# A change to a kernel

A Trainium2 kernel in raw Bass. Each change is traced through the code before it is run; then its result is given, and at the end why.

## The inputs

From the reference program:

~~~python
kernel_name = 'mk_recurrent_d2_jaxref_r8_7e1c09'
~~~

The reference program's inputs, by name, type and shape:

~~~text
L0_attn_x: float32 [8, 512, 128]
L0_attn_wq: float32 [128, 128]
L0_attn_wk: float32 [128, 128]
L0_attn_wv: float32 [128, 128]
L0_attn_wo: float32 [128, 128]
L0_ffn_positions: int32 [128]
L0_ffn_theta: float32 [32]
L0_ffn_gamma1: float32 [128]
L0_ffn_gamma2: float32 [128]
L0_ffn_q_w: float32 [128, 1024]
L0_ffn_q_b: float32 [1024]
L0_ffn_k_w: float32 [128, 1024]
L0_ffn_k_b: float32 [1024]
L0_ffn_v_w: float32 [128, 1024]
L0_ffn_v_b: float32 [1024]
L0_ffn_o_w: float32 [1024, 128]
L0_ffn_o_b: float32 [128]
L0_ffn_router_w: float32 [128, 31]
L0_ffn_router_b: float32 [31]
L0_ffn_sh_w1: float32 [128, 128]
L0_ffn_sh_b1: float32 [128]
L0_ffn_sh_w2: float32 [128, 128]
L0_ffn_sh_b2: float32 [128]
L0_ffn_re_w1: float32 [31, 128, 128]
L0_ffn_re_b1: float32 [31, 128]
L0_ffn_re_w2: float32 [31, 128, 128]
L0_ffn_re_b2: float32 [31, 128]
L1_attn_q_w: float32 [128, 128]
L1_attn_k_w: float32 [128, 128]
L1_attn_v_w: float32 [128, 128]
L1_attn_b_w: float32 [4, 128]
L1_attn_q_cw: float32 [128, 4]
L1_attn_k_cw: float32 [128, 4]
L1_attn_v_cw: float32 [128, 4]
L1_attn_fir_short_w: float32 [4, 32, 5]
L1_attn_fir_long_w: float32 [4, 32, 64]
L1_attn_mlp1_w: float32 [128, 144]
L1_attn_mlp1_b: float32 [128]
L1_attn_mlp2_w: float32 [4, 128]
L1_attn_mlp2_b: float32 [4]
L1_attn_logit_temp: float32 [1]
L1_attn_conv_res_logit: float32 [4]
L1_attn_norm_w: float32 [32]
L1_attn_o_w: float32 [128, 128]
L1_ffn_gate_W: float32 [8, 128]
L1_ffn_W_gate: float32 [8, 512, 128]
L1_ffn_W_up: float32 [8, 512, 128]
L1_ffn_W_down: float32 [8, 128, 512]
~~~

## The kernel

This version passes the check below. Parts that the changes do not touch are left out, as marked.

~~~python
from contextlib import ExitStack
import concourse.bass as bass
from concourse import mybir
import numpy as np
F32 = mybir.dt.float32
BF16 = mybir.dt.bfloat16
ALU = mybir.AluOpType
ACT = mybir.ActivationFunctionType
AX = mybir.AxisListType
P = 128
B, S = 8, 512
NB = S // P
NT = B * NB
NEG = -1.0e30
LN_EPS = 1e-5
H0, D0 = 16, 8
GROUPS_Q = (0, 0, 1, 1, 0, 2)
GROUPS_K = (0, 1, 0, 1, 2, 0)
R0 = len(GROUPS_Q) * D0
H1, D1 = 16, 64
NPAIR = H1 // 2
WCOLS = 2 * P + 4
# ... lines 23 to 28 stand in the diff
        self.eng, self.sem, self.n = eng, sem, 0
    def restart(self):
        self.eng.sem_clear(self.sem)
        self.n = 0
    def __call__(self, ins):
        self.n += 1
        ins.then_inc(self.sem, 1)
        self.eng.wait_ge(self.sem, self.n)
class Signals:
    def __init__(self, nc, ctx, prefix):
        self.nc, self.prefix, self.handles = nc, prefix, []
        ctx.callback(self.close)
    def __call__(self, name):
        self.handles.append(self.nc.alloc_semaphore(self.prefix + name))
# ... lines 43 to 46 left out
def after(eng, sem, count):
    if not isinstance(count, int) or count > 0:
        eng.wait_ge(sem, count)
def bc(ap, n, axis=1):
    u = ap.unsqueeze(axis)
    shape = list(u.shape)
    shape[axis] = n
    return u.to_broadcast(shape)
def prepare(nc, d, st):
    with ExitStack() as ctx:
        sb = lambda name, shape, dt=F32: ctx.enter_context(nc.sbuf_tensor("p_" + name, shape, dt))
        ps = [ctx.enter_context(nc.psum_tensor(f"prep_ps{i}", [P, 512], F32)) for i in range(7)]
        sem = Signals(nc, ctx, "p_")
# ... lines 60 to 83 left out
        parts = [sb(f"parts{i}", [P, 3, S], BF16) for i in range(2)]
        theta = sb("theta", [P, 1])
        sign = sb("sign", [P, 1])
        pos = sb("pos", [P, S])
        ang = sb("ang", [P, S])
# ... lines 89 to 94 stand in the diff
        ms_ready, rms_ready, xf_ready, acc_ready = sem("ms_ready"), sem("rms_ready"), sem("xf_ready"), sem("acc_ready")
        xnT_done, xfT_done, xnT_ready, xfT_ready = sem("xnT_done"), sem("xfT_done"), sem("xnT_ready"), sem("xfT_ready")
        qk_done, v_done, v_ready = sem("qk_done"), sem("v_done"), sem("v_ready")
        prod_ready, rot_ready, high_ready, rest_ready = sem("prod_ready"), sem("rot_ready"), sem("high_ready"), sem("rest_ready")
# ... lines 99 to 105 stand in the diff
                             (st["ident"][:, :], d["ident"]), (st["maskf"][:, 0, :], d["mask_q"]),
                             (st["maskf"][:, 1, :], d["mask_k"]), (theta[:, :], d["theta"]),
                             (sign[:, :], d["sign"]), (st["self"][:, :, :], d["sel"]),
                             (gamma[:, :], d["gamma1"].partition_broadcast(P)),
# ... lines 110 to 115 stand in the diff
                sp.wait_ge(xfT_ready, b + 1)
                sp.dma_start(d["xfT"][b, :, :], xfT[:, :]).then_inc(xfT_stored, 16)
                for i in range(2):
                    sp.wait_ge(low_ready, 2 * b + i + 1)
                    sp.dma_start(d["parts"][i, b, :, :, :].rearrange("t p s -> p t s"),
                                 parts[i][:, :, :]).then_inc(stores, 16)
            load(0, 0)
            load(1, 1)
            with sp.Fori(0, B // 2 - 1) as i:
                for s in range(2):
                    b = i * 2 + s
                    sp.wait_ge(xn_ready, b + 1)
                    load(b + 2, s)
                    store(b)
            store(B - 2)
            store(B - 1)
            sp.wait_ge(stores, 32 * B)
            sp.wait_ge(xfT_stored, 16 * B)
        @block.vector
        def _(v):
# ... lines 136 to 142 stand in the diff
            step(nc.vector.tensor_scalar(ang[:, :], pos[:, :], theta[:, 0:1], None, ALU.mult))
            step(nc.vector.tensor_scalar(turns[:, :], ang[:, :], float(1 / (2 * np.pi)), None, ALU.mult))
            step(nc.vector.tensor_scalar(turns[:, :], turns[:, :], 12582912.0, None, ALU.add))
            step(nc.vector.tensor_scalar(turns[:, :], turns[:, :], 12582912.0, None, ALU.subtract))
            c1 = 6.28125
# ... lines 148 to 158 left out
            step(nc.vector.tensor_tensor(red[:, :], red[:, :], over[:, :], ALU.subtract))
# ... lines 160 to 162 left out
            def norm(b, s):
# ... lines 164 to 173 left out
                step(nc.vector.reciprocal(rstd[:, :], sd[:, :]))
                v.wait_ge(xnT_done, b)
                v.wait_ge(ssq_ready, b)
                for t in range(NB):
                    last = nc.vector.tensor_scalar(xn[:, t, :], xs[s][:, t, :], mv[:, t, 0:1], rstd[:, t:t + 1],
                                                   ALU.subtract, ALU.mult)
# ... lines 180 to 183 left out
                step(nc.vector.reciprocal(rrms[:, :], rms[:, :]))
# ... lines 185 to 191 left out
                nc.vector.tensor_tensor(st["acc"][:, bass.ds(b * NB, NB), :], xf[:, :, :], bc(ob[:, :], NB), ALU.add)\
# ... lines 193 to 208 left out
        def _(g):
            with g.Fori(0, B) as b:
                for i in range(2):
                    g.wait_ge(prod_ready, 2 * b + i + 1)
                    nc.gpsimd.tensor_tensor(rot[i][:, :], t1[i][:, :], t2[i][:, :], ALU.add).then_inc(rot_ready, 1)
                    g.wait_ge(high_ready, 2 * b + i + 1)
                    nc.gpsimd.tensor_tensor(rest[i][:, :], rot[i][:, :], parts[i][:, 0, :], ALU.subtract)\
                        .then_inc(rest_ready, 1)
                    g.wait_ge(mid_ready, 2 * b + i + 1)
                    nc.gpsimd.tensor_tensor(parts[i][:, 2, :], rest[i][:, :], parts[i][:, 1, :], ALU.subtract)\
                        .then_inc(low_ready, 1)
        @block.scalar
        def _(a):
# ... lines 222 to 233 left out
            def copies(b):
                a.wait_ge(xnT_done, b + 1)
                a.wait_ge(v_done, b)
                nc.scalar.copy(xnT[:, :], ps[0][:, :]).then_inc(xnT_ready, 1)
                a.wait_ge(xfT_done, b + 1)
                a.wait_ge(xfT_stored, 16 * b)
                nc.scalar.copy(xfT[:, :], ps[1][:, :]).then_inc(xfT_ready, 1)
                a.wait_ge(v_done, b + 1)
                nc.scalar.copy(st["v0"][:, bass.ds(b * NB, NB), :, 0:D0],
                               ps[6][:, :].rearrange("p (t h e) -> p t h e", t=NB, h=H0)).then_inc(v_ready, 1)
            def split(b):
                a.wait_ge(stores, 32 * b)
                for i in range(2):
                    a.wait_ge(rot_ready, 2 * b + i + 1)
                    nc.scalar.copy(parts[i][:, 0, :], rot[i][:, :]).then_inc(high_ready, 1)
                    a.wait_ge(rest_ready, 2 * b + i + 1)
                    nc.scalar.copy(parts[i][:, 1, :], rest[i][:, :]).then_inc(mid_ready, 1)
            roots(0)
            copies(0)
            with a.Fori(1, B) as b:
                roots(b)
                split(b - 1)
                copies(b)
            split(B - 1)
        @block.tensor
        def _(pe):
            pe.wait_ge(consts_in, 16 * n_consts)
            with pe.Fori(0, B) as b:
                pe.wait_ge(xn_ready, b + 1)
                pe.wait_ge(xnT_ready, b)
                for t in range(NB):
                    last = nc.tensor.transpose(ps[0][:, t * P:(t + 1) * P], xn[:, t, :], st["ident"][:, :])
# ... lines 266 to 275 left out
                    last = nc.tensor.matmul(ps[6][:, t * P:(t + 1) * P], xnT[:, t * P:(t + 1) * P],
                                            w0[:, 4 * P:5 * P], start=True, stop=True)
                last.then_inc(v_done, 1)
                pe.wait_ge(xf_ready, b + 1)
                pe.wait_ge(xfT_ready, b)
# ... lines 281 to 497 stand in the diff
    n_pairs = NPAIR * B
    steps = 3 * n_pairs
    BLOCKS = (((3, 0),), ((2, 0), (0, 3 * P)), ((1, 0),))
    with ExitStack() as ctx:
        sb = lambda name, shape, dt=F32: ctx.enter_context(nc.sbuf_tensor("a1_" + name, shape, dt))
        ps = lambda name, shape: ctx.enter_context(nc.psum_tensor("a1_" + name, shape, F32))
        sem = Signals(nc, ctx, "a1_")
        two = lambda name, shape, dt=F32: [sb(f"{name}{i}", shape, dt) for i in range(2)]
        s_ps = [ps(f"s_ps{i}", [P, 2, 512]) for i in range(2)]
        pt_ps = ps("pt_ps", [P, 2, 512])
        X, Y = ps("x_ps", [P, 512]), ps("y_ps", [P, 512])
# ... lines 509 to 511 left out
        xT = two("xT", [P, S])
        tables = [[sb("cosq", [P, S]), sb("sinq", [P, S])], [st["cos1"], st["sin1"]]]
        qT, kT = two("qT", [P, S]), two("kT", [P, S])
        sw, t1, t2 = two("sw", [P, S]), two("t1", [P, S]), two("t2", [P, S])
        v_ = two("v", [P, NB, 4 * P])
        p = [sb(f"p{i}", [P, 2, 512]) for i in range(4)]
        nmax, den, rden = ([sb(f"{name}{i}", [P, 4]) for i in range(4)] for name in ("nmax", "den", "rden"))
        e = two("e", [P, 2, NB, S])
        cx = sb("cx", [P, NPAIR, S])
        oT = sb("oT", [P, S])
# ... lines 522 to 525 left out
        s_done, max_ready, exp_done, rden_ready = sem("s_done"), sem("max_ready"), sem("exp_done"), sem("rden_ready")
        p_ready, pT_done, e_ready = sem("p_ready"), sem("pT_done"), sem("e_ready")
        ctx_done, cx_ready, o_done, oT_ready = sem("ctx_done"), sem("cx_ready"), sem("o_done"), sem("oT_ready")
        y_done, acc_ready = sem("y_done"), sem("acc_ready")
        block = ctx.enter_context(nc.Block())
        halves = [slice(h * D1, (h + 1) * D1) for h in range(2)]
# ... lines 532 to 548 left out
        def _(pe):
            def project(n, c):
# ... lines 551 to 563 left out
                nc.tensor.matmul(X[:, :], w[:, k, c * P:(c + 1) * P], xT[b % 2][:, :], start=True, stop=True)\
                    .then_inc(qk_done, 1)
            def project_v(i):
# ... lines 567 to 576 left out
                nc.tensor.matmul(X[:, :], xT[b % 2][:, t * P:(t + 1) * P], wv[:, half * 512:(half + 1) * 512],
                                 start=True, stop=True).then_inc(vp_done, 1)
            def scores(g):
                n, out = g // 3, s_ps[g % 2]
                s = n % 2
                pe.wait_ge(rot_ready, 2 * n + 2)
                after(pe, exp_done, g - 1)
                for at, (i, c) in enumerate(BLOCKS[g % 3]):
                    for h, hh in enumerate(halves):
                        nc.tensor.matmul(out[:, h, c:c + width(i)], qT[s][hh, i * P:(i + 1) * P], kT[s][hh, 0:width(i)],
                                         start=(at == 0), stop=False, skip_group_check=True)
                for i, c in BLOCKS[g % 3]:
                    for h in range(2):
                        last = nc.tensor.matmul(out[:, h, c + i * P:c + width(i)], st["identb"][:, :], st["maskb"][:, 0, :],
                                                start=False, stop=True, skip_group_check=True)
                last.then_inc(s_done, 1)
            def transposes(g):
                pe.wait_ge(p_ready, g + 1)
                after(pe, e_ready, g)
                for i, c in BLOCKS[g % 3]:
                    for h in range(2):
                        for j in range(i + 1):
                            at = slice(c + j * P, c + (j + 1) * P)
                            last = nc.tensor.transpose(pt_ps[:, h, at], p[g % 4][:, h, at], st["ident"][:, :])
                last.then_inc(pT_done, 1)
            def values(n):
                k, s = n % NPAIR, (n // 4) % 2
                pe.wait_ge(e_ready, 3 * n + 3)
                pe.wait_ge(v_ready, NB * (n // 4) + NB)
                after(pe, cx_ready, n)
                if k == 0:
                    after(pe, acc_ready, n // NPAIR)
                for j in range(NB):
                    for h, hh in enumerate(halves):
                        at = (n % 4) * P + h * D1
                        last = nc.tensor.matmul(Y[hh, j * P:S], v_[s][:, j, at:at + D1], e[n % 2][:, h, j, j * P:S],
                                                start=(j == 0), stop=(j == NB - 1), skip_group_check=True)
                last.then_inc(ctx_done, 1)
# ... lines 615 to 620 left out
            def by_token(b):
                pe.wait_ge(oT_ready, b + 1)
                for t in range(NB):
                    last = nc.tensor.transpose(Y[:, t * P:(t + 1) * P], oT[:, t * P:(t + 1) * P], st["ident"][:, :])
                last.then_inc(y_done, 1)
# ... lines 626 to 655 left out
        def _(v):
# ... lines 657 to 660 left out
            def rotate(n, c):
# ... lines 662 to 664 left out
                nc.vector.stream_shuffle(sw[c][:, :], X[:, :], [i ^ 1 for i in range(32)]).then_inc(sw_ready, 1)
# ... lines 666 to 671 left out
            def maxima(g):
                v.wait_ge(s_done, g + 1)
                for at, (i, c) in enumerate(BLOCKS[g % 3]):
                    last = nc.vector.tensor_reduce(nmax[g % 4][:, 2 * at:2 * at + 2], s_ps[g % 2][:, :, c:c + width(i)],
                                                   AX.X, ALU.max, negate=True)
                last.then_inc(max_ready, 1)
            def reciprocals(g):
                v.wait_ge(exp_done, g + 1)
                cols = 2 * len(BLOCKS[g % 3])
                nc.vector.reciprocal(rden[g % 4][:, 0:cols], den[g % 4][:, 0:cols]).then_inc(rden_ready, 1)
            def biased(n):
# ... lines 683 to 686 left out
                nc.vector.tensor_scalar(cx[:, k, :], Y[:, :], wo[:, k, P:P + 1], None, ALU.add).then_inc(cx_ready, 1)
            def add(b):
                v.wait_ge(y_done, b + 1)
                at = st["acc"][:, b * NB:(b + 1) * NB, :]
                nc.vector.tensor_tensor(at, at, Y[:, :].rearrange("p (t d) -> p t d", d=P), ALU.add).then_inc(acc_ready, 1)
# ... lines 692 to 715 left out
        def _(gp):
            def rotated(n, c):
                gp.wait_ge(prod_ready, 2 * n + c + 1)
                after(gp, s_done, 3 * (n - 1))
                dst = (qT, kT)[c][n % 2]
                nc.gpsimd.tensor_tensor(dst[:, :], t1[c][:, :], t2[c][:, :], ALU.add).then_inc(rot_ready, 1)
            def scale(g):
                gp.wait_ge(rden_ready, g + 1)
                for at, (i, c) in enumerate(BLOCKS[g % 3]):
                    for h in range(2):
                        piece = p[g % 4][:, h, c:c + width(i)]
# ... lines 727 to 741 left out
        def _(a):
            def exps(g):
                a.wait_ge(max_ready, g + 1)
                after(a, pT_done, g - 3)
                after(a, rden_ready, g - 3)
                for at, (i, c) in enumerate(BLOCKS[g % 3]):
                    for h in range(2):
                        col = slice(2 * at + h, 2 * at + h + 1)
                        last = nc.scalar.activation(p[g % 4][:, h, c:c + width(i)], s_ps[g % 2][:, h, c:c + width(i)], ACT.Exp,
                                                    bias=nmax[g % 4][:, col], accum_out=den[g % 4][:, col])
                last.then_inc(exp_done, 1)
            def keep(g):
# ... lines 754 to 759 left out
                last.then_inc(e_ready, 1)
            def copy_v(i):
                group, t = i // NB, i % NB
                a.wait_ge(vp_done, i + 1)
                after(a, ctx_done, 4 * (group - 1))
                nc.scalar.copy(v_[group % 2][:, t, :], X[:, :]).then_inc(v_ready, 1)
            def copy_o(b):
                a.wait_ge(o_done, b + 1)
                after(a, y_done, b)
                nc.scalar.copy(oT[:, :], Y[:, :]).then_inc(oT_ready, 1)
# ... lines 770 to 782 left out
def route(nc, d, st):
    G = 2 * NB
    rounds = NT // G
    with ExitStack() as ctx:
        sb = lambda name, shape, dt=F32: ctx.enter_context(nc.sbuf_tensor("r_" + name, shape, dt))
        sem = Signals(nc, ctx, "r_")
        psb = lambda name: ctx.enter_context(nc.psum_tensor("r_" + name, [P, 512], F32))
# ... lines 790 to 800 left out
        top, den, rden, vmax, kmax = (sb(n, [P, G]) for n in ("top", "den", "rden", "vmax", "kmax"))
# ... lines 802 to 806 left out
        consts_in, stores, dve = sem("consts_in"), sem("stores"), sem("dve_steps")
# ... lines 808 to 812 left out
        def _(sp):
            for dst, src in ((gamma[:, :], d["gamma2"].partition_broadcast(P)), (wr[:, :], d["router_w"]),
                             (rb[:, :], d["router_b"].partition_broadcast(P)), (down[:, :], d["down"].partition_broadcast(P))):
                sp.dma_start(dst, src).then_inc(consts_in, 16)
# ... lines 817 to 823 left out
            sp.wait_ge(stores, 48 * rounds)
        @block.vector
        def _(v):
            step = Chain(v, dve)
            v.wait_ge(consts_in, 64)
            with v.Fori(0, rounds) as b:
                step.restart()
                at = st["acc"][:, bass.ds(b * G, G), :]
# ... lines 832 to 848 left out
                nc.vector.tensor_tensor(lg[:, :, :], lg[:, :, :], bc(top[:, :], NE, 2), ALU.subtract).then_inc(lg_ready, 1)
# ... lines 850 to 872 left out
                nc.vector.tensor_tensor(lo, rest[:, :, :], mid, ALU.subtract).then_inc(gates_ready, 1)
        @block.scalar
        def _(a):
            with a.Fori(0, rounds) as b:
# ... lines 877 to 889 left out
                nc.scalar.activation(ex[:, :, :], lg[:, :, :], ACT.Exp).then_inc(ex_ready, 1)
# ... lines 891 to 896 left out
        def _(pe):
            pe.wait_ge(consts_in, 64)
# ... lines 899 to 902 left out
                    last = nc.tensor.transpose(bank(anT_ps, t), an[:, t, :], st["ident"][:, :])
# ... lines 904 to 913 left out
                    nc.tensor.transpose(g3_ps[0:3 * NE, 64 * t:64 * t + 64].bitcast(BF16), g3[:, t, :], st["identb"][:, :])
                    last = nc.tensor.transpose(bank(gT_ps, t)[0:NE, :], gates[:, t, :], st["ident"][:, :])
                last.then_inc(gT_done, 1)
def experts(nc, d, st):
    n_exp = NE + 1
    per = 2 * n_exp
    SLOTS = 4
    with ExitStack() as ctx:
        sb = lambda name, shape, dt=F32: ctx.enter_context(nc.sbuf_tensor("x_" + name, shape, dt))
        sem = Signals(nc, ctx, "x_")
        psb = lambda name: ctx.enter_context(nc.psum_tensor("x_" + name, [P, 512], F32))
        two = lambda name, shape, dt=F32: [sb(f"{name}{i}", shape, dt) for i in range(2)]
        h_ps, g_ps, y_ps = ([psb(f"{n}{i}") for i in range(2)] for n in ("h_ps", "g_ps", "y_ps"))
        w = [sb(f"w{c}", [P, 2 * P + 1]) for c in range(SLOTS)]
        b2 = sb("b2", [NE, P])
# ... lines 929 to 938 left out
        consts_in, stores = sem("consts_in"), sem("stores")
# ... lines 940 to 942 left out
        used = [sem(f"used{c}") for c in range(SLOTS)]
# ... lines 944 to 949 left out
        def rounds(eng, unit, head=None, tail=None):
# ... lines 951 to 962 left out
        def wait_used_before(eng, r, i, c, q):
            if c:
                eng.wait_ge(used[c - 1], r * (2 * turns) + i * 2 + (q + 1))
            else:
                eng.wait_ge(used[SLOTS - 1], r * (2 * turns) + i * 2 + (q - 1))
        @block.sync
        def _(sp):
            for dst, src in ((b2[:, :], d["b2"]), (sh_b2[:, :], d["sh_b2"]),
                             (self_[:, :, :], d["sel_e"])):
                sp.dma_start(dst, src).then_inc(consts_in, 16)
            with sp.Fori(0, B // 2) as r:
                sp.wait_ge(y_ready, r * 2)
                for q in range(2):
                    for dst, name in ((anT, "anT"), (g3T, "g3T"), (gT, "gT")):
                        sp.dma_start(dst[q][:, :], d[name][r * 2 + q, :, :]).then_inc(seq_in[q], 16)
# ... lines 978 to 1051 left out
def join0(nc, d, st):
    with ExitStack() as ctx:
        sb = lambda name, shape, dt=F32: ctx.enter_context(nc.sbuf_tensor("j_" + name, shape, dt))
        sem = Signals(nc, ctx, "j_")
        psb = lambda name: ctx.enter_context(nc.psum_tensor("j_" + name, [P, 512], F32))
        y_ps, cT_ps, s_ps, hT_ps = psb("y_ps"), psb("cT_ps"), psb("s_ps"), psb("hT_ps")
# ... lines 1058 to 1065 left out
        y_done, cT_done, s_done, hT_done = sem("y_done"), sem("cT_done"), sem("s_done"), sem("hT_done")
# ... lines 1067 to 1082 left out
                nc.gpsimd.tensor_copy(cs[:, :, :], st["ctx0"][:, bass.ds(b * NB, NB), :]).then_inc(cs_ready, 1)
# ... lines 1084 to 1090 left out
                    last = nc.tensor.transpose(y_ps[:, k * P:(k + 1) * P], yT[:, k * P:(k + 1) * P], st["ident"][:, :])
# ... lines 1092 to 1095 left out
                    last = nc.tensor.transpose(cT_ps[:, k * P:(k + 1) * P], cs[:, k, :], st["ident"][:, :])
# ... lines 1097 to 1106 left out
                    last = nc.tensor.transpose(hT_ps[:, k * P:(k + 1) * P], hs[:, k, :], st["ident"][:, :])
                last.then_inc(hT_done, 1)
        @block.vector
        def _(v):
            step = Chain(v, dve)
            with v.Fori(0, B) as b:
                step.restart()
                at = st["acc"][:, bass.ds(b * NB, NB), :]
# ... lines 1115 to 1154 left out
def project1(nc, d, st):
    with ExitStack() as ctx:
        sb = lambda name, shape, dt=F32: ctx.enter_context(nc.sbuf_tensor("q_" + name, shape, dt))
        sem = Signals(nc, ctx, "q_")
        ps = [ctx.enter_context(nc.psum_tensor(f"q_ps{i}", [P, 512], F32)) for i in range(8)]
# ... lines 1160 to 1176 left out
        consts_in, stores, dve = sem("consts_in"), sem("stores"), sem("dve_steps")
# ... lines 1178 to 1184 left out
        sg_ready, zero = sem("sg_ready"), sem("zero")
# ... lines 1186 to 1217 left out
        def _(pe):
            pe.wait_ge(consts_in, 64)
            with pe.Fori(0, B) as b:
# ... lines 1221 to 1239 left out
                    last = nc.tensor.transpose(ps[7][:, t * P:(t + 1) * P], shT[:, t * P:(t + 1) * P], st["ident"][:, :])
# ... lines 1241 to 1245 left out
                        last = nc.tensor.transpose(ps[4 + i][:, t * P:(t + 1) * P], src[:, t, :], st["ident"][:, :])
# ... lines 1247 to 1249 left out
                for h in range(HL):
                    hh = slice(h * CH, (h + 1) * CH)
# ... lines 1252 to 1256 left out
        def _(v):
# ... lines 1258 to 1260 left out
            with v.Fori(0, B) as b:
# ... lines 1262 to 1295 left out
                heads = lambda ap: ap.rearrange("p (g e) -> p g e", e=CH)
# ... lines 1297 to 1339 left out
def filter_and_solve(nc, d, st):
    per = 8
    n = P // per
    with ExitStack() as ctx:
        sb = lambda name, shape, dt=F32: ctx.enter_context(nc.sbuf_tensor("l_" + name, shape, dt))
        sem = Signals(nc, ctx, "l_")
        ps = [ctx.enter_context(nc.psum_tensor(f"l_ps{i}", [P, 512], F32)) for i in range(2)]
# ... lines 1347 to 1349 left out
        piece = lambda ap, i: ap[:, i * 4:(i + 1) * 4, :].rearrange("p t c -> p (t c)")
# ... lines 1351 to 1372 left out
        def _(pe):
# ... lines 1374 to 1380 left out
            with pe.Fori(0, n // 2) as i:
                for s in range(2):
                    pe.wait_ge(band_in[s], i * 16 + 16)
                    pe.wait_ge(ready, i * 2)
                    for k in range(per):
                        c = i * (2 * per) + (s * per + k)
                        out = ps[s][:, k * NT:(k + 1) * NT]
                        nc.tensor.matmul(out, band[s][:, k, 0:P], tiles[:, :, 1:NB + 1, c], start=True, stop=False,
                                         skip_group_check=True)
# ... lines 1390 to 1416 left out
def scan(nc, d, st):
    with ExitStack() as ctx:
        sb = lambda name, shape, dt=F32: ctx.enter_context(nc.sbuf_tensor("c_" + name, shape, dt))
        sem = Signals(nc, ctx, "c_")
        ps = [ctx.enter_context(nc.psum_tensor(f"c_ps{i}", [P, 512], F32)) for i in range(8)]
# ... lines 1422 to 1426 left out
        at = sb("at", [P, HL, B, P])
# ... lines 1428 to 1431 left out
        consts_in, zero = sem("consts_in"), sem("zero")
# ... lines 1433 to 1462 left out
        def _(pe):
            pe.wait_ge(zero, 1)
            def clear(banks):
                for bank in banks:
                    nc.tensor.matmul(bank[:, :], zeros[0:1, 0:P], zeros[0:1, :], start=True, stop=False,
                                     skip_group_check=True)
# ... lines 1469 to 1568 left out
def gate1(nc, d, st):
    G = NB * HL
    with ExitStack() as ctx:
        sb = lambda name, shape, dt=F32: ctx.enter_context(nc.sbuf_tensor("g_" + name, shape, dt))
        sem = Signals(nc, ctx, "g_")
        ps = [ctx.enter_context(nc.psum_tensor(f"g_ps{i}", [P, 512], F32)) for i in range(8)]
# ... lines 1575 to 1577 left out
        b1 = sb("b1", [P, 1])
        b2 = sb("b2", [P, 4])
# ... lines 1580 to 1589 left out
        top, den, rden, rs = (sb(n, [P, G]) for n in ("top", "den", "rden", "rs"))
        mix, o, on, osq = (sb(n, [P, S]) for n in ("mix", "o", "on", "osq"))
        rt = sb("rt", [P, G])
        oT = sb("oT", [P, S])
        consts_in, zero, dve, act = sem("consts_in"), sem("zero"), sem("dve_steps"), sem("act_steps")
# ... lines 1595 to 1598 left out
        o_ready, osq_ready, ms_ready, rt_ready, on_ready = (sem(n) for n in ("o_ready", "osq_ready", "ms_ready", "rt_ready", "on_ready"))
        oT_done, oT_ready, y_done, y_ready = (sem(n) for n in ("oT_done", "oT_ready", "y_done", "y_ready"))
# ... lines 1601 to 1774 left out
                    last = nc.tensor.transpose(ps[5][:, t * P:(t + 1) * P], on[:, t * P:(t + 1) * P], st["ident"][:, :])
# ... lines 1776 to 1785 left out
def sinkhorn(nc, d, st):
    FOLD = 5
    with ExitStack() as ctx:
        sb = lambda name, shape, dt=F32: ctx.enter_context(nc.sbuf_tensor("k_" + name, shape, dt))
        sem = Signals(nc, ctx, "k_")
        lg_ps, t_ps, m_ps, s_ps = (ctx.enter_context(nc.psum_tensor("k_" + n, [P, 512], F32))
# ... lines 1792 to 1802 left out
        consts_in, lg_done, zero, dve = sem("consts_in"), sem("lg_done"), sem("zero"), sem("dve_steps")
# ... lines 1804 to 1822 left out
                nc.tensor.transpose(t_ps[0:NE2, 0:P], cm[:, :], st["ident"][:, :]).then_inc(cmT_done, 1)
                pe.wait_ge(topb_ready, i + 1)
                nc.tensor.matmul(m_ps[:, 0:NE2], topb[:, :], st["ident"][0:NE2, 0:NE2], start=True, stop=True)\
# ... lines 1826 to 1906 left out
def experts1(nc, d, st):
    F = DF // P
    with ExitStack() as ctx:
        sb = lambda name, shape, dt=F32: ctx.enter_context(nc.sbuf_tensor("f_" + name, shape, dt))
        sem = Signals(nc, ctx, "f_")
        bank = lambda n: ctx.enter_context(nc.psum_tensor("f_" + n, [P, 512], F32))
        g_ps, u_ps, y_ps = ([bank(f"{n}{i}") for i in range(2)] for n in ("g", "u", "y"))
# ... lines 1914 to 2028 left out
        sb = lambda name, shape, dt=F32, c=ctx: c.enter_context(nc.sbuf_tensor(name, shape, dt))
        st = state(nc, ctx)
# ... lines 2031 to 2033 left out
            st["ctx0"] = sb("ctx0", [P, NT, P], F32, c1)
            with ExitStack() as c2:
                st["v0"] = sb("v0", [P, NT, H0, D0 + 1], F32, c2)
# ... lines 2037 to 2107 left out
    same = (q // CH) == (k // CH)
# ... lines 2109 to 2112 left out
    blocks = [mlp1[:, :P].T]
# ... lines 2114 to 2155 left out
~~~

## The check

Each version is built for the chip and then run in the instruction-level simulator with its race detector on. The run must end, and the outputs must be finite and agree with the reference within bounds. A version can fail by a data race, a semaphore race, a deadlock, NaN or inf, wrong values, a read of memory that it has not written, or a refusal by the build. The simulator fills memory that was never written with NaN and refuses most reads of bytes that still belong to an earlier tile. The race detector takes semaphore waits and drains, with what follows from them, as order. Queue order serves between TensorE's matmuls and transposes, except in the row-tile case below; on another engine it does not order a compute instruction's write after an earlier compute instruction's read, whatever the distance. It also counts as data races, when nothing orders them, two engines on one PSUM bank and 32-partition quadrant, reads included; two matmuls from different row tiles of one tiling mode into one bank and quadrant; and two Pool instructions in which different Q7 cores both read or both write the same 16 partitions, the cores being counted from each operand's start partition. A wait on an engine's compute instruction covers its earlier compute instructions. Most reads of SBUF or PSUM bytes last written under another tensor's name are refused, padding included.

## Change 1, to the kernel above

~~~diff
--- before.py
+++ after.py
@@ -23,6 +23,7 @@
 NE, TOPK = 31, 3
 HL, CH, KC, KF, KL = 4, 32, 4, 5, 64
 NE2, DF, TOPK2, SINKHORN, SK_EPS = 8, 512, 2, 20, 0.05
+HALVES = (slice(0, P // 2), slice(P // 2, P))
 WIDTHS = [P * (i + 1) for i in range(NB)]
 class Chain:
     def __init__(self, eng, sem):
@@ -89,6 +90,7 @@
         turns = sb("turns", [P, S])
         red = sb("red", [P, S])
         over = sb("over", [P, S])
+        halves = sb("halves", [P, 3, 2, P])
         xfT_stored = sem("xfT_stored")
         consts_in, x_in = sem("consts_in"), [sem("x_in0"), sem("x_in1")]
         var_ready, sd_ready, xn_ready, ssq_ready = sem("var_ready"), sem("sd_ready"), sem("xn_ready"), sem("ssq_ready")
@@ -99,7 +101,7 @@
         mid_ready, low_ready, stores = sem("mid_ready"), sem("low_ready"), sem("stores")
         red_ready, sin_ready, dve, masks_ready = sem("red_ready"), sem("sin_ready"), sem("dve_steps"), sem("masks_ready")
         block = ctx.enter_context(nc.Block())
-        n_consts = 12
+        n_consts = 12 + 6
         @block.sync
         def _(sp):
             for dst, src in ((w0[:, :], d["w0"]), (c0[:, :], d["cos0"]), (s0[:, :], d["sin0"]),
@@ -110,6 +112,9 @@
                              (ob[:, :], d["o_b"].partition_broadcast(P)),
                              (pos[:, :], d["pos"].partition_broadcast(P))):
                 sp.dma_start(dst, src).then_inc(consts_in, 16)
+            for i, name in enumerate(("ident", "mask_q", "mask_k")):
+                for rows in HALVES:
+                    sp.dma_start(halves[rows, i, :, :], d[name].rearrange("(z r) c -> r z c", z=2)).then_inc(consts_in, 16)
             def load(b, s):
                 sp.dma_start(xs[s][:, :, :], d["x"][b, :, :].rearrange("(t p) d -> p t d", p=P)).then_inc(x_in[s], 16)
             def store(b):
@@ -136,7 +141,7 @@
             step = Chain(v, dve)
             v.wait_ge(consts_in, 16 * n_consts)
             for dst, src in ((st["identb"][:, :], st["ident"][:, :]), (st["maskb"][:, :, :], st["maskf"][:, :, :]),
-                             (st["selb"][:, :, :], st["self"][:, :, :])):
+                             (st["selb"][:, :, :], st["self"][:, :, :]), (st["halfb"][:, :, :, :], halves[:, :, :, :])):
                 last = nc.vector.tensor_copy(dst, src)
             last.then_inc(masks_ready, 1)
             step(nc.vector.memset(st["v0"][:, :, :, :], 1.0))
@@ -281,217 +286,252 @@
                 for t in range(NB):
                     last = nc.tensor.transpose(ps[1][:, t * P:(t + 1) * P], xf[:, t, :], st["ident"][:, :])
                 last.then_inc(xfT_done, 1)
-class Regions:
-    def __init__(self, nc, ctx, name):
-        self.banks = [ctx.enter_context(nc.psum_tensor(f"{name}{i}", [P, 512], F32)) for i in range(8)]
-    def scores(self, r, i):
-        b0, b1, b2 = self.banks[3 * r:3 * r + 3]
-        return (b1[:, 384:512], b2[:, 0:256], b1[:, 0:384], b0[:, :])[i]
-    def shift_rows(self, r):
-        return self.banks[3 * r + 2][0:2, 256:512].bitcast(BF16)
-    def whole(self, r):
-        b0, b1, b2 = self.banks[3 * r:3 * r + 3]
-        return b0[:, :], b1[:, :], b2[:, 0:256]
-E_AT = [0, 512, 1024, 512 + 384]
-def e_cols(j, i):
-    at = E_AT[j] + (i - j) * P
-    return slice(at, at + P)
+E_AT = [0, 640, 1024, 512]
 def attn0(nc, d, st):
-    n_heads = B * H0
-    per = 8
-    n_quads, rounds = n_heads // 4, n_heads // per
+    n_pairs = B * H0 // 2
+    per_seq = H0 // 2
     scale = float(1.0 / np.sqrt(np.float32(D0)))
+    Q_STEPS = (((3, 0),), ((2, 0), (0, 3 * P)), ((1, 0),))
+    K_STEPS = (((0, 0),), ((3, 0), (1, P)), ((2, 0),))
+    E_STEP = (0, 512, 1024)
+    STEP_WIDTH = (512, 512, 256)
+    SHIFT = 32
+    ROWS = 6 * D0 + 2
+    ahead = 2
+    order = [("q", g) for g in range(3 * ahead)]
+    for g in range(3 * n_pairs):
+        if g + 3 * ahead < 3 * n_pairs:
+            order.append(("q", g + 3 * ahead))
+        order.append(("k", g))
+    place = {step: i for i, step in enumerate(order)}
     with ExitStack() as ctx:
         sb = lambda name, shape, dt=F32: ctx.enter_context(nc.sbuf_tensor("a0_" + name, shape, dt))
+        ps = lambda name, shape, dt=F32: ctx.enter_context(nc.psum_tensor("a0_" + name, shape, dt))
         sem = Signals(nc, ctx, "a0_")
-        rg = Regions(nc, ctx, "a0_ps")
-        oT_ps, o_ps = rg.banks[6:8]
-        qs = sb("qs", [P, 2, H0, S], BF16)
-        ks = sb("ks", [P, 2, H0, S], BF16)
-        shift = [sb(f"shift{i}", [P, NB]) for i in range(2)]
-        shift2 = [sb(f"shift2{i}", [P, NB, 2], BF16) for i in range(2)]
-        rows = [sb(f"rows{i}", [2, 512], BF16) for i in range(2)]
-        e = [sb(f"e{i}", [P, 1280]) for i in range(per)]
+        ring = [ps(f"s_ps{i}", [P, 2, 512]) for i in range(3)]
+        rows_ps = ps("rows_ps", [P, 2, 512], BF16)
+        Y = ps("y_ps", [P, 512])
+        qs = sb("qs", [P, 2, per_seq, S], BF16)
+        ks = sb("ks", [P, 2, per_seq, S], BF16)
+        shift = [sb(f"shift{i}", [P, NB, 2]) for i in range(2)]
+        shift2 = [sb(f"shift2{i}", [P, NB, 3 * SHIFT + 2], BF16) for i in range(2)]
+        e = [sb(f"e{i}", [P, 2, 1280]) for i in range(4)]
         vq = [sb(f"vq{i}", [P, NB, 4, 32]) for i in range(2)]
         oT = [sb(f"oT{i}", [P, S]) for i in range(2)]
         rden = [sb(f"rden{i}", [P, NB, 4]) for i in range(2)]
-        zero, vq_zero = sem("zero"), sem("vq_zero")
+        ones_set, vq_zero, shift_zero, rows_zero = sem("ones_set"), sem("vq_zero"), sem("shift_zero"), sem("rows_zero")
         stacks_in = [sem("stacks_in0"), sem("stacks_in1")]
-        s_part, max_ready, high_ready, shift_ready = sem("s_part"), sem("max_ready"), sem("high_ready"), sem("shift_ready")
-        rowsT_done, rows_ready, sT_part, e_part = sem("rowsT_done"), sem("rows_ready"), sem("sT_part"), sem("e_part")
+        s_done, max_ready, high_ready, shift_ready = sem("s_done"), sem("max_ready"), sem("high_ready"), sem("shift_ready")
+        rowsT_done, rows_ready, sT_done, e_ready = sem("rowsT_done"), sem("rows_ready"), sem("sT_done"), sem("e_ready")
         vq_ready, oT_done, oT_ready, o_done = sem("vq_ready"), sem("oT_done"), sem("oT_ready"), sem("o_done")
         rden_ready, o_ready = sem("rden_ready"), sem("o_ready")
         block = ctx.enter_context(nc.Block())
-        def heads(eng, round_):
-            round_(0, True, False)
-            with eng.Fori(1, rounds - 1) as i:
-                round_(i, False, False)
-            round_(rounds - 1, False, True)
+        used = [slice(h * P // 2, h * P // 2 + ROWS) for h in range(2)]
+        shift_rows = [slice(h * P // 2 + SHIFT, h * P // 2 + SHIFT + 2) for h in range(2)]
+        n_loads = 2 * (len(GROUPS_Q) + len(GROUPS_K))
+        def bank_of(kind, g):
+            return ring[place[kind, g] % 3]
+        def wait_bank(eng, kind, g):
+            at = place[kind, g]
+            if at >= 3:
+                was, before = order[at - 3]
+                eng.wait_ge(max_ready if was == "q" else e_ready, before + 1)
         @block.sync
         def _(sp):
-            def load(b, slot):
+            def load(b):
+                slot = b % 2
                 for dst, i, groups in ((qs, 0, GROUPS_Q), (ks, 1, GROUPS_K)):
                     for r, part in enumerate(groups):
-                        sp.dma_start(dst[r * D0:(r + 1) * D0, slot, :, :],
-                                     d["parts"][i, b, part, :, :].rearrange("(h e) s -> e h s", e=D0))\
-                            .then_inc(stacks_in[slot], 16)
-            sp.wait_ge(zero, 2)
-            load(0, 0)
-            load(1, 1)
-            with sp.Fori(1, B // 2) as i:
-                for slot in range(2):
-                    b = 2 * i + slot
-                    sp.wait_ge(sT_part, 3 * H0 * (b - 1))
-                    load(b, slot)
+                        src = d["parts"][i, b, part, :, :].rearrange("(p two e) s -> two e p s", two=2, e=D0)
+                        for h in range(2):
+                            at = h * P // 2 + r * D0 + (0 if r < 4 else 2)
+                            sp.dma_start(dst[at:at + D0, slot, :, :], src[h, :, :, :]).then_inc(stacks_in[slot], 16)
+            load(0)
+            load(1)
+            for b in range(2, B):
+                sp.wait_ge(sT_done, 3 * per_seq * (b - 1))
+                load(b)
         @block.gpsimd
         def _(gp):
-            nc.gpsimd.memset(qs[:, :, :, :], 0.0).then_inc(zero, 1)
-            for s in range(2):
-                last = nc.gpsimd.memset(vq[s][:, :, :, :], 0.0)
-            last.then_inc(vq_zero, 1)
-            gp.wait_ge(vq_zero, 1)
-            def copy_v(q, s):
+            def clear_rows(b):
+                after(gp, sT_done, 3 * per_seq * (b - 1))
+                for h in range(2):
+                    last = nc.gpsimd.memset(qs[shift_rows[h], b % 2, :, :], 0.0)
+                last.then_inc(rows_zero, 1)
+                gp.wait_ge(rows_zero, b + 1)
+            clear_rows(0)
+            for i in range(2):
+                nc.gpsimd.memset(vq[i][:, :, :, :], 0.0).then_inc(vq_zero, 1)
+                gp.wait_ge(vq_zero, i + 1)
+            def copy_v(q):
                 after(gp, oT_done, q - 1)
                 b, h = q // 4, (q % 4) * 4
-                nc.gpsimd.tensor_copy(vq[s][:, :, :, 0:D0 + 1], st["v0"][:, bass.ds(b * NB, NB), bass.ds(h, 4), :])\
+                nc.gpsimd.tensor_copy(vq[q % 2][:, :, :, 0:D0 + 1], st["v0"][:, b * NB:(b + 1) * NB, h:h + 4, :])\
                     .then_inc(vq_ready, 1)
-            for q in range(2):
-                copy_v(q, q)
-            with gp.Fori(1, n_quads // 2) as i:
-                for s in range(2):
-                    copy_v(2 * i + s, s)
+            for q in range(n_pairs // 2):
+                if q % 4 == 0 and q // 4 + 1 < B:
+                    after(gp, vq_ready, q)
+                    clear_rows(q // 4 + 1)
+                copy_v(q)
         @block.tensor
         def _(pe):
-            def scores(n, r):
-                b, h = n // H0, n % H0
-                for part, blocks in enumerate(((3,), (2, 0), (1,))):
-                    after(pe, e_part, 3 * (n - 2) + (part + 1))
-                    for i in blocks:
-                        out = rg.scores(r, i)
-                        nc.tensor.matmul(out, qs[:, b % 2, h, i * P:(i + 1) * P], ks[:, b % 2, h, 0:(i + 1) * P],
-                                         start=True, stop=False)
-                        last = nc.tensor.matmul(out[:, i * P:(i + 1) * P], st["identb"][:, :], st["maskb"][:, 0, :],
-                                                start=False, stop=True)
-                    last.then_inc(s_part, 1)
-            def shift_rows(n, r):
+            def masks(out, steps, kind, diagonal):
+                for c, i in steps:
+                    at = c + diagonal(i)
+                    for z in range(2):
+                        for h, hh in enumerate(HALVES):
+                            last = nc.tensor.matmul(out[:, h, at:at + P], st["halfb"][hh, 0, z, :],
+                                                    st["halfb"][hh, kind, z, :], start=False, stop=z == 1,
+                                                    skip_group_check=True)
+                return last
+            def by_query(g):
+                n, k = g // 3, g % 3
+                b, p = n // per_seq, n % per_seq
+                out = bank_of("q", g)
+                if k == 0 and p == 0:
+                    pe.wait_ge(stacks_in[b % 2], (b // 2 + 1) * n_loads * 16)
+                    pe.wait_ge(rows_zero, b + 1)
+                    pe.wait_ge(ones_set, 1)
+                wait_bank(pe, "q", g)
+                for at, (i, c) in enumerate(Q_STEPS[k]):
+                    for h in range(2):
+                        nc.tensor.matmul(out[:, h, c:c + (i + 1) * P], qs[used[h], b % 2, p, i * P:(i + 1) * P],
+                                         ks[used[h], b % 2, p, 0:(i + 1) * P], start=(at == 0), stop=False,
+                                         skip_group_check=True)
+                masks(out, [(c, i) for i, c in Q_STEPS[k]], 1, lambda i: i * P).then_inc(s_done, 1)
+            def turn_shifts(n):
                 pe.wait_ge(shift_ready, n + 1)
+                after(pe, rows_ready, n - 1)
                 for i in range(NB):
-                    last = nc.tensor.transpose(rg.shift_rows(r)[:, i * P:(i + 1) * P], shift2[r][:, i, :],
+                    last = nc.tensor.transpose(rows_ps[0:3 * SHIFT + 2, n % 2, i * P:(i + 1) * P], shift2[n % 2][:, i, :],
                                                st["identb"][:, :])
                 last.then_inc(rowsT_done, 1)
-            def transposed(n, r):
-                b, h = n // H0, n % H0
-                pe.wait_ge(rows_ready, n + 1)
-                for blocks in ((0,), (1, 3), (2,)):
-                    for j in blocks:
-                        out = rg.scores(r, NB - 1 - j)
-                        nc.tensor.matmul(out, ks[:, b % 2, h, j * P:(j + 1) * P], qs[:, b % 2, h, j * P:S],
-                                         start=True, stop=False)
-                        nc.tensor.matmul(out[:, 0:P], st["identb"][:, :], st["maskb"][:, 1, :], start=False, stop=False)
-                        last = nc.tensor.matmul(out, st["selb"][0:2, 0, :], rows[r][:, j * P:S], start=False, stop=True)
-                    last.then_inc(sT_part, 1)
-            def values(q, s):
-                pe.wait_ge(e_part, 12 * q + 12)
+            def by_key(g):
+                n, k = g // 3, g % 3
+                b, p = n // per_seq, n % per_seq
+                out = bank_of("k", g)
+                if k == 0:
+                    pe.wait_ge(rows_ready, n + 1)
+                wait_bank(pe, "k", g)
+                for at, (j, c) in enumerate(K_STEPS[k]):
+                    for h in range(2):
+                        nc.tensor.matmul(out[:, h, c:c + S - j * P], ks[used[h], b % 2, p, j * P:(j + 1) * P],
+                                         qs[used[h], b % 2, p, j * P:S], start=(at == 0), stop=False, skip_group_check=True)
+                masks(out, [(c, j) for j, c in K_STEPS[k]], 2, lambda j: 0).then_inc(sT_done, 1)
+            def values(q):
+                pe.wait_ge(e_ready, 6 * q + 6)
                 pe.wait_ge(vq_ready, q + 1)
-                after(pe, oT_ready, q)
+                after(pe, o_ready, q)
                 for j in range(NB):
                     for k in range(4):
-                        last = nc.tensor.matmul(oT_ps[32 * k:32 * k + 32, j * P:S], vq[s][:, j, k, :],
-                                                e[4 * s + k][:, E_AT[j]:E_AT[j] + S - j * P],
+                        last = nc.tensor.matmul(Y[32 * k:32 * k + 32, j * P:S], vq[q % 2][:, j, k, :],
+                                                e[(2 * q + k // 2) % 4][:, k % 2, E_AT[j]:E_AT[j] + S - j * P],
                                                 start=(j == 0), stop=(j == NB - 1), skip_group_check=True)
                 last.then_inc(oT_done, 1)
-            def by_token(q, s):
+            def by_token(q):
                 pe.wait_ge(oT_ready, q + 1)
-                after(pe, o_ready, q)
                 for t in range(NB):
-                    last = nc.tensor.transpose(o_ps[:, t * P:(t + 1) * P], oT[s][:, t * P:(t + 1) * P], st["ident"][:, :])
+                    last = nc.tensor.transpose(Y[:, t * P:(t + 1) * P], oT[q % 2][:, t * P:(t + 1) * P], st["ident"][:, :])
                 last.then_inc(o_done, 1)
-            def round_(i, first, last):
-                for k in range(per):
-                    n, r, q, s = i * per + k, k % 2, 2 * i + k // 4, k // 4
-                    shift_rows(n, r)
-                    if k == per - 1 and not last:
-                        b = (n + 1) // H0
-                        pe.wait_ge(stacks_in[0], ((b // 2) + 1) * (12 * 16))
-                        pe.wait_ge(stacks_in[1], ((b + 1) // 2) * (12 * 16))
-                    if not (k == per - 1 and last):
-                        scores(n + 1, 1 - r)
-                    transposed(n, r)
-                    if k % 4 == 1 and not (first and s == 0):
-                        values(q - 1, 1 - s)
-                    if k % 4 == 3 and not (first and s == 0):
-                        by_token(q - 1, 1 - s)
-            pe.wait_ge(stacks_in[0], 12 * 16)
-            scores(0, 0)
-            heads(pe, round_)
-            values(n_quads - 1, 1)
-            by_token(n_quads - 1, 1)
+            for g in range(3 * ahead):
+                by_query(g)
+            pe.wait_ge(shift_zero, 1)
+            turn_shifts(0)
+            for g in range(3 * n_pairs):
+                n, k = g // 3, g % 3
+                if g + 3 * ahead < 3 * n_pairs:
+                    by_query(g + 3 * ahead)
+                by_key(g)
+                if k == 0 and n + 1 < n_pairs:
+                    turn_shifts(n + 1)
+                if k == 1 and n % 2 == 0 and n >= 2:
+                    values(n // 2 - 1)
+                if k == 1 and n % 2 == 1 and n >= 3:
+                    by_token(n // 2 - 1)
+            values(n_pairs // 2 - 1)
+            by_token(n_pairs // 2 - 1)
         @block.vector
         def _(v):
-            def maxima(n, r):
+            def maxima(g):
+                n, k = g // 3, g % 3
+                v.wait_ge(s_done, g + 1)
+                if k == 0:
+                    after(v, shift_ready, n - 1)
+                for i, c in Q_STEPS[k]:
+                    last = nc.vector.tensor_reduce(shift[n % 2][:, i, :], bank_of("q", g)[:, :, c:c + (i + 1) * P],
+                                                   AX.X, ALU.max, negate=True)
+                last.then_inc(max_ready, 1)
+            def split(n):
+                v.wait_ge(max_ready, 3 * n + 3)
                 after(v, rowsT_done, n - 1)
-                for part, blocks in enumerate(((3,), (2, 0), (1,))):
-                    v.wait_ge(s_part, 3 * n + (part + 1))
-                    for i in blocks:
-                        last = nc.vector.tensor_reduce(shift[r][:, i:i + 1], rg.scores(r, i), AX.X, ALU.max, negate=True)
-                last.then_inc(max_ready, 1)
-                v.wait_ge(max_ready, n + 1)
-                nc.vector.tensor_copy(shift2[r][:, :, 0], shift[r][:, :]).then_inc(high_ready, 1)
+                high, low = (shift2[n % 2][:, :, SHIFT + i:3 * SHIFT + 2:2 * SHIFT] for i in range(2))
+                nc.vector.tensor_copy(high, shift[n % 2][:, :, :]).then_inc(high_ready, 1)
                 v.wait_ge(high_ready, n + 1)
-                nc.vector.tensor_tensor(shift2[r][:, :, 1], shift[r][:, :], shift2[r][:, :, 0], ALU.subtract)\
-                    .then_inc(shift_ready, 1)
-            def normed(q, s):
+                nc.vector.tensor_tensor(low, shift[n % 2][:, :, :], high, ALU.subtract).then_inc(shift_ready, 1)
+            def normed(q):
                 v.wait_ge(o_done, q + 1)
                 b, h = q // 4, (q % 4) * 4
-                o = o_ps[:, :].rearrange("p (t h e) -> p t h e", t=NB, h=4)
-                nc.vector.reciprocal(rden[s][:, :, :], o[:, :, :, D0]).then_inc(rden_ready, 1)
+                o = Y[:, :].rearrange("p (t h e) -> p t h e", t=NB, h=4)
+                nc.vector.reciprocal(rden[q % 2][:, :, :], o[:, :, :, D0]).then_inc(rden_ready, 1)
                 v.wait_ge(rden_ready, q + 1)
-                out = st["ctx0"][:, bass.ds(b * NB, NB), bass.ds(h * D0, 4 * D0)].rearrange("p t (h e) -> p t h e", h=4)
-                nc.vector.tensor_tensor(out, o[:, :, :, 0:D0], bc(rden[s][:, :, :], D0, 3), ALU.mult).then_inc(o_ready, 1)
-            def round_(i, first, last):
-                for k in range(per):
-                    n, r, q, s = i * per + k, k % 2, 2 * i + k // 4, k // 4
-                    if not (k == per - 1 and last):
-                        maxima(n + 1, 1 - r)
-                    if k % 4 == 3 and not (first and s == 0):
-                        normed(q - 1, 1 - s)
-            nc.vector.memset(ks[:, :, :, :], 0.0).then_inc(zero, 1)
-            maxima(0, 0)
-            heads(v, round_)
-            normed(n_quads - 1, 1)
+                out = st["ctx0"][:, b * NB:(b + 1) * NB, h * D0:(h + 4) * D0].rearrange("p t (h e) -> p t h e", h=4)
+                nc.vector.tensor_tensor(out, o[:, :, :, 0:D0], bc(rden[q % 2][:, :, :], D0, 3), ALU.mult).then_inc(o_ready, 1)
+            for h in range(2):
+                last = nc.vector.memset(ks[shift_rows[h], :, :, :], 1.0)
+            last.then_inc(ones_set, 1)
+            for i in range(2):
+                last = nc.vector.memset(shift2[i][:, :, :], 0.0)
+            last.then_inc(shift_zero, 1)
+            v.wait_ge(shift_zero, 1)
+            for n in range(ahead):
+                for k in range(3):
+                    maxima(3 * n + k)
+                split(n)
+            for g in range(3 * n_pairs):
+                n, k = g // 3, g % 3
+                if g + 3 * ahead < 3 * n_pairs:
+                    maxima(g + 3 * ahead)
+                    if k == 2:
+                        split(n + ahead)
+                if k == 1 and n % 2 == 1 and n >= 3:
+                    normed(n // 2 - 1)
+            normed(n_pairs // 2 - 1)
         @block.scalar
         def _(a):
-            def copy_rows(n, r):
+            def copy_rows(n):
                 a.wait_ge(rowsT_done, n + 1)
-                after(a, sT_part, 3 * (n - 1))
-                nc.scalar.copy(rows[r][:, :], rg.shift_rows(r)).then_inc(rows_ready, 1)
-            def exps(n, r, k):
-                at = 0
-                for part, piece in enumerate(rg.whole(r)):
-                    a.wait_ge(sT_part, 3 * n + (part + 1))
-                    nc.scalar.activation(e[k][:, at:at + piece.shape[1]], piece, ACT.Exp, scale=scale).then_inc(e_part, 1)
-                    at += piece.shape[1]
-            def copy_values(q, s):
+                b, p = n // per_seq, n % per_seq
+                for h in range(2):
+                    last = nc.scalar.copy(qs[shift_rows[h], b % 2, p, :], rows_ps[shift_rows[h], n % 2, :])
+                last.then_inc(rows_ready, 1)
+            def exps(g):
+                n, k = g // 3, g % 3
+                a.wait_ge(sT_done, g + 1)
+                if k == 0:
+                    after(a, oT_done, n // 2 - 1)
+                at, w = E_STEP[k], STEP_WIDTH[k]
+                nc.scalar.activation(e[n % 4][:, :, at:at + w], bank_of("k", g)[:, :, 0:w], ACT.Exp, scale=scale)\
+                    .then_inc(e_ready, 1)
+            def copy_values(q):
                 a.wait_ge(oT_done, q + 1)
                 after(a, o_done, q - 1)
-                nc.scalar.copy(oT[s][:, :], oT_ps[:, :]).then_inc(oT_ready, 1)
-            def round_(i, first, last):
-                for k in range(per):
-                    n, r, q, s = i * per + k, k % 2, 2 * i + k // 4, k // 4
-                    copy_rows(n, r)
-                    if k % 4 == 0:
-                        after(a, oT_done, q - 1)
-                    exps(n, r, k)
-                    if k % 4 == 2 and not (first and s == 0):
-                        copy_values(q - 1, 1 - s)
-            heads(a, round_)
-            copy_values(n_quads - 1, 1)
+                nc.scalar.copy(oT[q % 2][:, :], Y[:, :]).then_inc(oT_ready, 1)
+            copy_rows(0)
+            for g in range(3 * n_pairs):
+                n, k = g // 3, g % 3
+                exps(g)
+                if k == 0 and n + 1 < n_pairs:
+                    copy_rows(n + 1)
+                if k == 1 and n % 2 == 0 and n >= 2:
+                    copy_values(n // 2 - 1)
+            copy_values(n_pairs // 2 - 1)
 def state(nc, ctx):
     sb = lambda name, shape, dt=F32: ctx.enter_context(nc.sbuf_tensor(name, shape, dt))
     return {
         "ident": sb("ident", [P, P]), "identb": sb("identb", [P, P], BF16),
         "maskf": sb("maskf", [P, 2, P]), "maskb": sb("maskb", [P, 2, P], BF16),
         "self": sb("self", [4, 2, P]), "selb": sb("selb", [4, 2, P], BF16),
+        "halfb": sb("halfb", [P, 3, 2, P], BF16),
         "sin1": sb("sin1", [P, S]), "cos1": sb("cos1", [P, S]),
     }
 def attn1(nc, d, st):
~~~

### Trace

1. Hunks in order.
 - `HALVES`: two 64-row slices.
 - `prepare`: SBUF `halves [P,3,2,P]`, `n_consts = 12 + 6`, six DMAs on `consts_in`, one more DVE cast into `st["halfb"]`.
 - `attn0`: `Regions` and the runtime loops go. Heads run as 64 pairs, unrolled. PSUM is `ring` (three `[P,2,512]`), `rows_ps` (bf16) and `Y`. `qs`/`ks` carry the shift rows at partitions 32:34 and 96:98. New semaphores: `s_done`, `sT_done`, `e_ready`, `rows_zero`, `ones_set`, `shift_zero`.
 - `state`: `halfb [P,3,2,P]` bf16.

2. Constants. The old list has w0, c0, s0, ident, mask_q, mask_k, theta, sign, self, gamma, ob and pos, which is 12. The new loop makes 3 × 2 = 6 DMAs, so 18 × 16 = 288 is reachable. Each moves `"(z r) c -> r z c"`, giving [64, 2, 128] on both sides. Both halves of `halves` are filled before `v.wait_ge(consts_in, 16 * n_consts)` passes. The `halfb` cast comes last and carries `masks_ready`.

3. Space. PSUM: 3 × 2 banks, plus `rows_ps` at 2·512·2 = 2048 bytes (one bank), plus `Y`: 8 banks. In attn0 SBUF shrinks (qs and ks 32 KiB to 16 KiB each, `e` 40 KiB either way). Elsewhere growth is 1.5 KiB, and 3 KiB more in `prepare`; those totals cannot be formed.

4. Row tiles. Do two row tiles meet in one bank? `qs[used[h], ...]` is 0:50 or 64:114, so h selects row tile 0 or 64, and the output `out[:, h, ...]` is bank h of the ring slot. The mask matmuls use `st["halfb"][hh, ...]`, rows 0:64 or 64:128, into the same `out[:, h, ...]`. A bank therefore only ever sees one row tile, for q and k steps alike. `Y` and `rows_ps` are written with 128 rows only. The PSUM page of the Trainium skill forbids different row tiles on one bank at once; this layout keeps them apart.

5. Mask values and flags. `halfb[r,0,z,:]` is ident row z·64+r and `halfb[r,kind,z,:]` the matching mask row, so z = 0, 1 sums to the whole mask. Kind 1 is mask_q at column c+i·P, kind 2 is mask_k at c. `start=(at == 0)` clears bank h; the second block of step 1 (columns 384:512 for q, 128:512 for k) finds clear bits and overwrites; masks then add. This fits the PSUM page's rule that one start per bank serves groups on disjoint columns.

6. Operand rows. Groups 0–3 land on rows 0–31, groups 4 and 5 on 34–49 (`+ 2`), and 32:34 are the shift rows: 50 in all. ks there is 1.0 by DVE memset (`ones_set`), qs is 0 by Pool memset (`rows_zero`). `by_query` waits for both and for `stacks_in` at (b//2+1)·24·16; each load makes 12 × 2 = 24 DMAs. Head index 2p+h matches `"(p two e) s -> two e p s"`. All 50 rows are written before reading. Starts 0, 32, 64 and 96 are the only engine starts used.

7. Shift rows. `SHIFT + i:3 * SHIFT + 2:2 * SHIFT` gives columns 32, 96 for high and 33, 97 for low, two each, matching `shift [P,NB,2]`. The transpose of 98 columns writes partitions 0:98, so 32:34 and 96:98 hold high and low per h. The rest of `shift2` is zeroed first, under `shift_zero`.

8. `rows_ps` is one bank for both parities. Can `turn_shifts(n+1)` write while ACT copies pair n? Its own wait, `after(pe, rows_ready, n - 1)` with n+1, asks only for n, one short. But PE issues it after `by_key(3n)`, which ran `pe.wait_ge(rows_ready, n + 1)`. That orders copy n before the transpose for every n; pair 0 has no predecessor.

9. Ring. Order is q0..q5, q6, k0, q7, k1, ... and PE issues in that order. k0 (place 7) waits on q4, `max_ready` 5. q8 (place 10) waits on k0, `e_ready` 1. q13 (place 20) waits on place 17 = k5, `e_ready` 6. k7 (place 21) waits on q12, `max_ready` 13. In the tail, g = 186 on, only k steps remain, and the list matches. Readers wait `s_done` g+1 or `sT_done` g+1, so no two engines share a slot.

10. Can it lock? ACT at g=7 waits `oT_done` 1; PE issues `values(0)` at g=7 after q13 and k7, needing `e_ready` 6, exps 0–5, already issued by ACT. DVE `split(3)` at g=5 waits `rowsT_done` 2, sent after k0. PE `turn_shifts(3)` at g=6 needs `shift_ready` 4, which is that split. PE `values(1)` at g=13 needs `o_ready` 1, from `normed(0)` at DVE g=10, after `maxima(16)`, whose q16 PE issues at g=10. q16 (place 26) waits on place 23 = k8, `e_ready` 9, after `copy_values(0)`. At the end `values(31)` and `by_token(31)` meet `copy_values(31)` and `normed(31)`. It progresses.

11. `Y`: values wait `o_ready` q; copy waits `oT_done`; transposes wait `oT_ready`; normed waits `o_done`. One closed chain. `e[n%4]`: pair 4 waits `oT_done` 1 (e[0], e[1] consumed), pair 6 waits 2. E_AT = [0,640,1024,512] agrees with K_STEPS placed at 0, 512, 1024.

12. Reuse of qs. `load(b)` and `clear_rows(b)` wait `sT_done` 24(b−1), all of sequence b−2; PE's wait point covers its earlier query reads too. `copy_rows(n)` follows `rowsT_done`, hence split, maxima, and that pair's query matmuls, which followed `rows_zero`. Both the overwrite and the zero are ordered. Pool reaches q=4, `clear_rows(2)`, needing 24; PE needs `rows_zero` 3 only at g=42.

13. Pool cores. The memset at 32:34 starts its cores at partition 32, while `vq` operands start at 0, so different cores write partitions 32–47. Is it ordered? After each clear stands `gp.wait_ge(rows_zero, b + 1)`; before each clear from q=4 on `after(gp, vq_ready, q)`; after the vq memsets `gp.wait_ge(vq_zero, i + 1)`. Those waits give the order that the check's rule on Q7 cores asks for.

14. DVE hazards. `maxima` for pair n waits `shift_ready` n−1, so split n−2 has read `shift`; split waits its own `max_ready` 3n+3, then `high_ready`. `rden[q%2]` reuse follows through `o_ready` into `values(q)`.

15. Weighing: no fault was found. The riskiest access is the transpose into the shared `rows_ps` bank beside ACT's copy, closed by `pe.wait_ge(rows_ready, n + 1)` in `by_key`. Residual doubts are a stepped slice on a tensor and names used in unseen lines. The forecast is a pass.

Verdict before the run: it passes the check (chance of passing: 87 in 100).

### Result

The version passed the check. It also gave the right result on a Trainium2 chip.

## Why change 1 passed

A near version failed with a data race:

~~~text
RaceCondition: Serialization hazard (Pool instruction with Q7 core 0 writing SBUF partitions 32-47 then Pool instruction with Q7 core 2 writing SBUF partitions 32-47): the earlier instruction is Pool instruction #65 and engine Pool is only synchronized with Pool instructions through #64 when the current instruction issues; two Q7 cores both reading, or both writing, the same 16 SBUF partitions at the same time can corrupt data and hang the Pool engine (seen on trn2 hardware). Make the Pool engine wait for the earlier instruction's completion before it issues the current one.
Earlier instruction:
[cut]
~~~

From that version to this one:

~~~diff
--- before.py
+++ after.py
@@ -359,6 +359,6 @@
                     last = nc.gpsimd.memset(qs[shift_rows[h], b % 2, :, :], 0.0)
                 last.then_inc(rows_zero, 1)
+                gp.wait_ge(rows_zero, b + 1)
             clear_rows(0)
-            gp.wait_ge(rows_zero, 1)
             for i in range(2):
                 nc.gpsimd.memset(vq[i][:, :, :, :], 0.0).then_inc(vq_zero, 1)
@@ -371,4 +371,5 @@
             for q in range(n_pairs // 2):
                 if q % 4 == 0 and q // 4 + 1 < B:
+                    after(gp, vq_ready, q)
                     clear_rows(q // 4 + 1)
                 copy_v(q)
~~~

The near version broke on Pool. `clear_rows` writes `qs[shift_rows[h], ...]` from partition 32, so its Q7 core 0 writes in 32-47. The `vq` memsets and copies start at 0, so there core 2 writes 32-47. The deciding rule is the task's checker rule, which the message repeats: two cores must not write the same 16 partitions unordered. The GPSIMD page adds that Pool's order is no barrier between cores.

`gp.wait_ge(rows_zero, b + 1)` inside `clear_rows` orders every clear before the next `copy_v`. `after(gp, vq_ready, q)` orders earlier copies before the next clear: at q=4 it waits for 4, all copies issued.

The near version waited for a clear only once, with `gp.wait_ge(rows_zero, 1)` after `clear_rows(0)`. Its message has core 0, then core 2, on 32-47. That fits a later `clear_rows` memset followed by a `copy_v`, likely `clear_rows(1)` and `copy_v(0)`; the text that names the operands is cut. The reverse order, closed by the `vq_ready` wait, is shown by no run.

The trace in hindsight. The forecast was right. Step 13 decided it: it counted cores from each operand's start and named `gp.wait_ge(rows_zero, b + 1)`, `after(gp, vq_ready, q)` and `gp.wait_ge(vq_zero, i + 1)`, the first two being the lines that the near version lacked in this form. Step 15 ranked the `rows_ps` bank as riskiest; that access is indeed closed by `pe.wait_ge(rows_ready, n + 1)` in `by_key`. Recounted: 18 × 16 = 288 increments, 24 DMAs a load, ring places 7, 10, 20, 21 and 26, and `rows_zero` 3 first needed at g=42 all hold. The pass settles step 15's doubts on the stepped slice and unseen names, and step 3's open space totals.

To carry over. When a change adds Pool writes at a nonzero start partition beside Pool writes from partition 0, count the Q7 cores from each operand's start and look for a completion wait between them in both orders, on every trip and not only the first.
